# Handing the double-buffered h slots between VectorE and GpSimd by a pre-charged credit semaphore, and peeling the first groups of the TensorE stream

A Trainium2 kernel in raw Bass, reviewed for correctness before it was run.

## The reference

~~~python
import numpy as np
import jax
import jax.numpy as jnp
def _softmax(x, axis=-1):
    return jax.nn.softmax(x, axis=axis)
def _gelu(x):
    return jax.nn.gelu(x, approximate=True)
def _silu(x):
    return jax.nn.silu(x)
def _sigmoid(x):
    return jax.nn.sigmoid(x)
def _layernorm(x, axis=-1, eps=1e-05):
    m = jnp.mean(x, axis=axis, keepdims=True)
    v = jnp.var(x, axis=axis, keepdims=True)
    return (x - m) / jnp.sqrt(v + eps)
def _scatter_add(tgt, idx, src, axis=0):
    return tgt.at[idx].add(src)
def _segment_sum(src, seg, n):
    return jax.ops.segment_sum(src, seg, n)
kernel_name = 'mk_adj_resnorm_d1_adj_r2_e74a3f'
def setup_inputs(seed: int=0):
    np.random.seed(seed)
    _w = jnp.asarray
    def _rec_inputs():
        import jax
        import jax.numpy as jnp
        _gk = jax.random.key(seed)
        x = -0.000929 + 1 * jax.random.normal(jax.random.fold_in(_gk, 1), (8192, 64), jnp.float32)
        _w = (1.0 + jnp.arange(8192, dtype=jnp.float32)) ** (-0.5)
        _w = _w / _w.mean()
        _pij = jnp.clip(0.000488281 * _w[:, None] * _w[None, :], 0.0, 1.0)
        _a = jax.random.uniform(jax.random.fold_in(_gk, 2), (8192, 8192)) < _pij
        _a = jnp.logical_or(_a, jnp.eye(8192, dtype=bool))
        _af = _a.astype(jnp.float32)
        _af = _af * jax.random.uniform(jax.random.fold_in(_gk, 3), (8192, 8192), jnp.float32, 0.05, 1)
        adj = _af
        return (x, adj)
    x, adj = _rec_inputs()
    def _L0_gnn_setup():
        import jax, jax.numpy as jnp
        import numpy as np
        P_DROP = 0.1
        key = jax.random.key(seed)
        k1, k2, k3 = jax.random.split(key, 3)
        N, D = (8192, 64)
        x = jax.random.normal(k1, (N, D), dtype=jnp.float32)
        adj = jax.random.uniform(k2, (N, N), dtype=jnp.float32)
        u = jax.random.uniform(k3, (N, D), dtype=jnp.float32)
        return {'x': x, 'adj': adj, 'u': u}
    _L0_gnn_all = _L0_gnn_setup()
    _L0_gnn_in = {k: v for k, v in _L0_gnn_all.items() if k in ('u',)}
    del _L0_gnn_all
    return {'x': x, 'adj': adj, 'L0_gnn_u': _L0_gnn_in['u']}
def reference(x, adj, L0_gnn_u):
    import jax
    import jax.numpy as jnp
    def _L0_gnn_ref(x, adj, u):
        import jax, jax.numpy as jnp
        import numpy as np
        P_DROP = 0.1
        keep = (u >= P_DROP).astype(x.dtype)
        x_drop = x * keep / (1.0 - P_DROP)
        return jnp.matmul(adj, x_drop)
    x = _layernorm(x + _L0_gnn_ref(x, adj, L0_gnn_u), axis=-1)
    return x
_drawn_inputs = setup_inputs
def setup_inputs(seed=0):
    import zlib
    import numpy as np
    out = dict(_drawn_inputs(seed))
    spreads = {}
    factors = {}
    for name, (base, spread) in spreads.items():
        noise = np.random.default_rng([zlib.crc32(name.encode()), seed]).standard_normal(out[name].shape)
        drawn = base * np.exp(spread * noise) if base else spread * noise
        out[name] = jnp.asarray(drawn.astype(out[name].dtype))
    for name, factor in factors.items():
        out[name] = (out[name] * factor).astype(out[name].dtype)
    return out
~~~

## The kernel before

This version passed the check below.

~~~python
from contextlib import ExitStack
import concourse.bass as bass
from concourse import mybir
F32 = mybir.dt.float32
ALU = mybir.AluOpType
P = 128
Q = 4
B = 32
P_DROP = 0.1
EPS = 1e-5
def build(nc, x, adj, u, out):
    N, D = x.shape
    ROWS = 512
    G = N // ROWS
    KQ = N // Q
    KC = 512
    C = KQ // KC
    J = KC // B
    TH = ROWS // B // 2
    UNITS = 2 * C
    RING = 4
    W = ROWS // P
    LOADED = 16 * Q
    assert G % 2 == 0 and UNITS % RING == 0 and C % 2 == 0 and 2 * D == P
    adj_v = adj.rearrange("(g t r) (q k) -> g q r t k", g=G, r=B, q=Q)
    x_v = x.rearrange("(q k s) d -> q s k d", q=Q, s=B)
    u_v = u.rearrange("(q k s) d -> q s k d", q=Q, s=B)
    x_rows = x.rearrange("(g p w) d -> g p (w d)", g=G, w=W)
    out_rows = out.rearrange("(g p w) d -> g p (w d)", g=G, w=W)
    with ExitStack() as ctx:
        def sb(name, shape):
            return ctx.enter_context(nc.sbuf_tensor(name, shape, F32))
        def psum(name, shape):
            return ctx.enter_context(nc.psum_tensor(name, shape, F32))
        def sem(name):
            return ctx.enter_context(nc.semaphore(name))
        adj_in = sb("adj_in", [P, RING, TH * KC])
        adj_t = sb("adj_t", [P, 2, J * ROWS])
        x_drop = sb("x_drop", [P, C * J, D])
        u_sb = sb("u_sb", [P, C * J, D])
        fold = sb("fold", [P, D])
        sums = sb("sums", [P, ROWS])
        x_res = sb("x_res", [P, 2, W * D])
        h = sb("h", [P, 2, W * D])
        stats = sb("stats", [P, W, 6])
        mean_var = sb("mean_var", [P, 2, W, 2])
        var_eps = sb("var_eps", [P, 2, W])
        neg_half = sb("neg_half", [P, W])
        rstd = sb("rstd", [P, W])
        y = sb("y", [P, 2, W * D])
        acc = [psum(f"acc{i}", [P, 512]) for i in range(2)]
        agg = psum("agg", [P, 512])
        adj_loaded = [sem(f"adj_loaded{i}") for i in range(RING)]
        x_loaded = sem("x_loaded")
        x_dropped = sem("x_dropped")
        unit_turned = sem("unit_turned")
        chunk_used = sem("chunk_used")
        sums_copied = sem("sums_copied")
        agg_ready = sem("agg_ready")
        res_loaded = [sem(f"res_loaded{i}") for i in range(2)]
        h_ready = sem("h_ready")
        stats_ready = sem("stats_ready")
        stats_aggregated = sem("stats_aggregated")
        var_ready = sem("var_ready")
        rstd_ready = sem("rstd_ready")
        centred = sem("centred")
        y_ready = sem("y_ready")
        out_stored = [sem(f"out_stored{i}") for i in range(2)]
        fold_step = sem("fold_step")
        const_ready = sem("const_ready")
        def load_units(eng, quads, g, units, first):
            for n in units:
                if not first or n >= RING:
                    eng.wait_ge(unit_turned, g * UNITS + n - RING + 1)
                c, half = n // 2, n % 2
                for q in quads:
                    dst = adj_in[q * B:(q + 1) * B, n % RING, :].rearrange("p (t k) -> p t k", t=TH)
                    src = adj_v[g, q, :, half * TH:(half + 1) * TH, c * KC:(c + 1) * KC]
                    eng.dma_start(dst, src).then_inc(adj_loaded[n % RING], 16)
        def load_stream(eng, quads):
            load_units(eng, quads, 0, range(2), True)
            for q in quads:
                eng.dma_start(x_drop[q * B:(q + 1) * B, :, :], x_v[q]).then_inc(x_loaded, 16)
                eng.dma_start(u_sb[q * B:(q + 1) * B, :, :], u_v[q]).then_inc(x_loaded, 16)
            load_units(eng, quads, 0, range(2, UNITS), True)
            with eng.Fori(1, G) as g:
                load_units(eng, quads, g, range(UNITS), False)
        block = ctx.enter_context(nc.Block())
        @block.sync
        def _(sp):
            load_stream(sp, (0, 1))
        @block.scalar
        def _(act):
            load_stream(act, (2, 3))
        @block.vector
        def _(dve):
            def turn_units(g, units, first):
                for n in units:
                    c, half = n // 2, n % 2
                    dve.wait_ge(adj_loaded[n % RING], (g * (UNITS // RING) + n // RING + 1) * LOADED)
                    if half == 0 and (not first or c >= 2):
                        dve.wait_ge(chunk_used, g * C + c - 1)
                    src = adj_in[:, n % RING, :].rearrange("p (t j r) -> p t j r", t=TH, j=J)
                    dst = adj_t[:, c % 2, :].rearrange("p (j t r) -> p t j r", j=J, r=B)
                    nc.vector.transpose(dst[:, half * TH:(half + 1) * TH], src).then_inc(unit_turned, 1)
            def copy_sums(g, b):
                dve.wait_ge(chunk_used, (g + 1) * C)
                nc.vector.tensor_copy(sums[:, :], acc[b][:, :]).then_inc(sums_copied, 1)
            def add_residual(g, b):
                dve.wait_ge(agg_ready, g + 1)
                dve.wait_ge(res_loaded[b], (g - b) * 8 + 16)
                if not isinstance(g, int) or g >= 2:
                    dve.wait_ge(y_ready, g - 1)
                nc.vector.scalar_tensor_tensor(out=h[:, b, :], in0=agg[:, 0:W * D], scalar=1.0 / (1.0 - P_DROP),
                                               in1=x_res[:, b, :], op0=ALU.mult, op1=ALU.add).then_inc(h_ready, 1)
            def row_stats(b):
                for w in range(W):
                    nc.vector.bn_stats(out=stats[:, w, :], in_=h[:, b, w * D:(w + 1) * D]).then_inc(stats_ready, 1)
            def aggregate_stats(b):
                for w in range(W):
                    nc.vector.bn_aggr(out=mean_var[:, b, w, :], in_=stats[:, w, :]).then_inc(stats_aggregated, 1)
            def add_eps(b):
                nc.vector.tensor_scalar(var_eps[:, b, :], mean_var[:, b, :, 1], EPS, None, ALU.add).then_inc(var_ready, 1)
            def group(g, b):
                turn_units(g, range(0, 2), False)
                copy_sums(g - 1, 1 - b)
                turn_units(g, range(2, 4), False)
                add_residual(g - 1, 1 - b)
                dve.wait_ge(h_ready, g)
                turn_units(g, range(4, 5), False)
                row_stats(1 - b)
                dve.wait_ge(stats_ready, g * W)
                turn_units(g, range(5, 6), False)
                aggregate_stats(1 - b)
                dve.wait_ge(stats_aggregated, g * W)
                turn_units(g, range(6, 7), False)
                add_eps(1 - b)
                turn_units(g, range(7, UNITS), False)
            turn_units(0, range(2), True)
            dve.wait_ge(x_loaded, 2 * Q * 16)
            for c in range(C):
                steps = slice(c * J, (c + 1) * J)
                nc.vector.scalar_tensor_tensor(out=x_drop[:, steps, :], in0=u_sb[:, steps, :], scalar=P_DROP,
                                               in1=x_drop[:, steps, :], op0=ALU.is_ge,
                                               op1=ALU.mult).then_inc(x_dropped, 1)
            turn_units(0, range(2, UNITS), True)
            group(1, 1)
            with dve.Fori(1, G // 2) as pair:
                group(2 * pair, 0)
                group(2 * pair + 1, 1)
            copy_sums(G - 1, 1)
            add_residual(G - 1, 1)
            dve.wait_ge(h_ready, G)
            row_stats(1)
            dve.wait_ge(stats_ready, G * W)
            aggregate_stats(1)
            dve.wait_ge(stats_aggregated, G * W)
            add_eps(1)
        @block.tensor
        def _(pe):
            def contract(g, b, chunks, first):
                for c in chunks:
                    pe.wait_ge(unit_turned, g * UNITS + 2 * c + 2)
                    if first:
                        pe.wait_ge(x_dropped, c + 1)
                    if c == 0 and not first:
                        pe.wait_ge(sums_copied, g - 1)
                    for j in range(J):
                        half = j % 2
                        last = nc.tensor.matmul(acc[b][half * D:(half + 1) * D, :], x_drop[:, c * J + j, :],
                                                adj_t[:, c % 2, j * ROWS:(j + 1) * ROWS],
                                                start=(c == 0 and j < 2), stop=(c == C - 1 and j >= J - 2))
                    last.then_inc(chunk_used, 1)
            def fold_halves(g):
                pe.wait_ge(sums_copied, g + 1)
                for w in range(W):
                    last = nc.tensor.matmul(agg[:, w * D:(w + 1) * D],
                                            sums[:, :].rearrange("k (p w) -> k w p", w=W)[:, w, :], fold[:, :],
                                            start=True, stop=True)
                last.then_inc(agg_ready, 1)
            def group(g, b):
                contract(g, b, range(0, 1), False)
                if isinstance(g, int) and g == 1:
                    pe.wait_ge(const_ready, 1)
                fold_halves(g - 1)
                contract(g, b, range(1, C), False)
            contract(0, 0, range(C), True)
            group(1, 1)
            with pe.Fori(1, G // 2) as pair:
                group(2 * pair, 0)
                group(2 * pair + 1, 1)
            fold_halves(G - 1)
        @block.gpsimd
        def _(pool):
            def load_residual(g, b, first):
                if not first:
                    pool.wait_ge(h_ready, g - 1)
                pool.dma_start(x_res[:, b, :], x_rows[g]).then_inc(res_loaded[b], 16)
            def normalise(g, b, first):
                pool.wait_ge(var_ready, g + 1)
                nc.gpsimd.tensor_tensor(rstd[:, :], var_eps[:, b, :], neg_half[:, :], ALU.pow).then_inc(rstd_ready, 1)
                if not first:
                    pool.wait_ge(out_stored[b], (g - b) * 8)
                y_rows = y[:, b, :].rearrange("p (w d) -> p w d", w=W)
                nc.gpsimd.tensor_tensor(y_rows, h[:, b, :].rearrange("p (w d) -> p w d", w=W),
                                        mean_var[:, b, :, 0:1].broadcast_to([P, W, D]),
                                        ALU.subtract).then_inc(centred, 1)
                pool.wait_ge(rstd_ready, g + 1)
                pool.wait_ge(centred, g + 1)
                last = nc.gpsimd.tensor_tensor(y_rows, y_rows, rstd[:, :].rearrange("p (w d) -> p w d", d=1).broadcast_to([P, W, D]),
                                               ALU.mult)
                last.then_inc(y_ready, 1)
                pool.wait_ge(y_ready, g + 1)
                pool.dma_start(out_rows[g], y[:, b, :]).then_inc(out_stored[b], 16)
            load_residual(0, 0, True)
            load_residual(1, 1, True)
            nc.gpsimd.memset(fold[:, :], 0.0).then_inc(fold_step, 1)
            nc.gpsimd.memset(neg_half[:, :], -0.5).then_inc(fold_step, 1)
            pool.wait_ge(fold_step, 2)
            nc.gpsimd.affine_select(out=fold[:, :], in_=fold[:, :], compare_op=ALU.not_equal, fill=1.0, base=0,
                                    pattern=[[-1, D]], channel_multiplier=1).then_inc(fold_step, 1)
            pool.wait_ge(fold_step, 3)
            nc.gpsimd.affine_select(out=fold[:, :], in_=fold[:, :], compare_op=ALU.not_equal, fill=1.0, base=-D,
                                    pattern=[[-1, D]], channel_multiplier=1).then_inc(const_ready, 1)
            for b in range(2):
                normalise(b, b, True)
                load_residual(b + 2, b, False)
            with pool.Fori(1, G // 2 - 1) as pair:
                for b in range(2):
                    normalise(2 * pair + b, b, False)
                    load_residual(2 * pair + b + 2, b, False)
            for b in range(2):
                normalise(G - 2 + b, b, False)
            for b in range(2):
                pool.wait_ge(out_stored[b], G // 2 * 16)
def kernel(x, adj, L0_gnn_u):
    import numpy as np
    import concourse.bacc as bacc
    from concourse.bass_utils import run_bass_kernel_spmd
    nc = bacc.Bacc("TRN2", target_bir_lowering=False, num_devices=1)
    arrays, args = {}, []
    for name, a in (("x", x), ("adj", adj), ("u", L0_gnn_u)):
        a = np.ascontiguousarray(a)
        arrays[name] = a
        args.append(nc.dram_tensor(name, a.shape, mybir.dt.from_np(a.dtype), kind="ExternalInput").ap())
    out = nc.dram_tensor("out", x.shape, F32, kind="ExternalOutput").ap()
    build(nc, *args, out)
    r = run_bass_kernel_spmd(nc, [arrays], core_ids=[0])
    return r.results[0]["out"]
~~~

## The change

The change replaces the `y_ready` counter with a credit counter, `h_free`. GpSimd raises it by two at the start, one for each slot of `h`, and by one more each time a group is normalised, so `add_residual` can use the same wait for every group with no special case for the first two. On TensorE, the bank-reuse wait gets its own flag, `bank_used`. Group 1 is written out in line with its one-time `const_ready` wait, leaving `group` as a plain loop body.

~~~diff
--- before.py
+++ after.py
@@ -63,9 +63,9 @@
         stats_aggregated = sem("stats_aggregated")
         var_ready = sem("var_ready")
         rstd_ready = sem("rstd_ready")
         centred = sem("centred")
-        y_ready = sem("y_ready")
+        h_free = sem("h_free")
         out_stored = [sem(f"out_stored{i}") for i in range(2)]
         fold_step = sem("fold_step")
         const_ready = sem("const_ready")
         def load_units(eng, quads, g, units, first):
@@ -108,10 +108,9 @@
                 nc.vector.tensor_copy(sums[:, :], acc[b][:, :]).then_inc(sums_copied, 1)
             def add_residual(g, b):
                 dve.wait_ge(agg_ready, g + 1)
                 dve.wait_ge(res_loaded[b], (g - b) * 8 + 16)
-                if not isinstance(g, int) or g >= 2:
-                    dve.wait_ge(y_ready, g - 1)
+                dve.wait_ge(h_free, g + 1)
                 nc.vector.scalar_tensor_tensor(out=h[:, b, :], in0=agg[:, 0:W * D], scalar=1.0 / (1.0 - P_DROP),
                                                in1=x_res[:, b, :], op0=ALU.mult, op1=ALU.add).then_inc(h_ready, 1)
             def row_stats(b):
                 for w in range(W):
@@ -157,14 +156,14 @@
             dve.wait_ge(stats_aggregated, G * W)
             add_eps(1)
         @block.tensor
         def _(pe):
-            def contract(g, b, chunks, first):
+            def contract(g, b, chunks, first=False, bank_used=True):
                 for c in chunks:
                     pe.wait_ge(unit_turned, g * UNITS + 2 * c + 2)
                     if first:
                         pe.wait_ge(x_dropped, c + 1)
-                    if c == 0 and not first:
+                    if c == 0 and bank_used:
                         pe.wait_ge(sums_copied, g - 1)
                     for j in range(J):
                         half = j % 2
                         last = nc.tensor.matmul(acc[b][half * D:(half + 1) * D, :], x_drop[:, c * J + j, :],
@@ -178,15 +177,16 @@
                                             sums[:, :].rearrange("k (p w) -> k w p", w=W)[:, w, :], fold[:, :],
                                             start=True, stop=True)
                 last.then_inc(agg_ready, 1)
             def group(g, b):
-                contract(g, b, range(0, 1), False)
-                if isinstance(g, int) and g == 1:
-                    pe.wait_ge(const_ready, 1)
+                contract(g, b, range(0, 1))
                 fold_halves(g - 1)
-                contract(g, b, range(1, C), False)
-            contract(0, 0, range(C), True)
-            group(1, 1)
+                contract(g, b, range(1, C))
+            contract(0, 0, range(C), first=True, bank_used=False)
+            contract(1, 1, range(0, 1), bank_used=False)
+            pe.wait_ge(const_ready, 1)
+            fold_halves(0)
+            contract(1, 1, range(1, C))
             with pe.Fori(1, G // 2) as pair:
                 group(2 * pair, 0)
                 group(2 * pair + 1, 1)
             fold_halves(G - 1)
@@ -208,11 +208,12 @@
                 pool.wait_ge(rstd_ready, g + 1)
                 pool.wait_ge(centred, g + 1)
                 last = nc.gpsimd.tensor_tensor(y_rows, y_rows, rstd[:, :].rearrange("p (w d) -> p w d", d=1).broadcast_to([P, W, D]),
                                                ALU.mult)
-                last.then_inc(y_ready, 1)
-                pool.wait_ge(y_ready, g + 1)
+                last.then_inc(h_free, 1)
+                pool.wait_ge(h_free, g + 3)
                 pool.dma_start(out_rows[g], y[:, b, :]).then_inc(out_stored[b], 16)
+            pool.sem_inc(h_free, 2)
             load_residual(0, 0, True)
             load_residual(1, 1, True)
             nc.gpsimd.memset(fold[:, :], 0.0).then_inc(fold_step, 1)
             nc.gpsimd.memset(neg_half[:, :], -0.5).then_inc(fold_step, 1)
~~~

## The check

The check is the build for the chip, then a run in the instruction-level simulator with its race detector on. The run must end, and the outputs must be finite and agree with the reference within bounds. The ways it can end:

A. it passes
B. a data race: two accesses to the same memory (SBUF, PSUM or DRAM) that nothing orders, a PSUM bank conflict among them
C. a semaphore race: a wait that different increments can meet, or an increment or clear that is not ordered with a wait and can change what the wait sees
D. deadlock or hang: instructions wait on each other for ever, whether the build finds the cycle, the simulator stops, or the run times out
E. NaN or inf turns up in an output or on the way
F. wrong values: finite, but they differ from the reference by more than the check allows
G. a read of memory that was never written or still holds another tile's data, or an access out of bounds
H. the build refuses the kernel: no space, an operand or instruction that the hardware rules do not allow, or a check of the builder such as low-precision accumulation
I. the chip stops the program with an error

## The review, before the run

With N = 8192 and D = 64, the constants are G = 16, C = 4, UNITS = 8, J = 16 and W = 4.

**`h_free` arithmetic.** This is the place that deserves the least trust. GpSimd starts with `pool.sem_inc(h_free, 2)`, and each `normalise(g)` adds 1 on its final multiply. After `normalise(g)` completes, the value is g + 3.
- `add_residual(g, b)` overwrites `h[:, b]`, last read by `normalise(g - 2)`. That call leaves the count at g + 1, which is exactly `dve.wait_ge(h_free, g + 1)`.
- Groups 0 and 1 wait for 1 and 2. The initial credit meets both.
- Group 2 waits for 3, which needs `normalise(0)`. Group 15 waits for 16, which needs `normalise(13)`.
- The old wait `y_ready >= g - 1` has simply been shifted by two.

**GpSimd's own wait.** `pool.wait_ge(h_free, g + 3)` comes after the group's own increment, so the store reads a finished `y`. It also keeps the next group's `pow` from overwriting `rstd` while the multiply reads it. In the loop g is `2 * pair + b`, so the values run 5 to 16. The tail uses 17 and 18, and the total is 2 + 16 = 18.

**Can the wrong increment meet a wait?** All increments come from GpSimd. The `sem_inc` is first in its program. The first engine increment needs `var_ready >= 1`, which needs `add_residual(0)`, which needs `h_free >= 1`. So the credit always precedes the engine increments. The skill page "PSUM — Partial Sum Buffer" warns that a sequencer increment does not signal completion of earlier engine work. Here it stands for no earlier work, because both slots really are free.

**`var_eps` and `mean_var`.** For group g their slots are rewritten after `add_residual(g)`, which has waited for `normalise(g - 2)`. All reads in that call precede its last increment: the `pow` by `rstd_ready`, the subtract by `centred`. Safe.

**TensorE peel.** The old `group(1, 1)` waited on `sums_copied` for g - 1 = 0, which is always true. Dropping it through `bank_used=False` loses nothing, since `acc[1]` is fresh. Groups 2 to 15 keep the default and wait `sums_copied >= g - 1`, the copy of group g - 2 out of the same bank. Only group 0 passes `first=True`, so the `x_dropped` waits stay where they were. `contract(1, 1, range(1, C))` has no c = 0. `const_ready` still precedes `fold_halves(0)`. The matmul order and `start`/`stop` flags are unchanged.

**`agg` and `sums`.** `fold_halves(g)` waits for `copy_sums(g)`, which follows `add_residual(g - 1)` and its `dve.wait_ge(h_ready, g)`. `copy_sums(g)` follows `agg_ready >= g`, so `sums` has been read. Safe.

**`x_res` and `y`.** `load_residual(g)` waits `h_ready >= g - 1`, so the read by group g - 2 is over. `y` waits `out_stored[b] >= (g - b) * 8`, which is 16 for groups 2 and 3. Unchanged.

**Deadlock.** The credit waits on nothing. In group g, VectorE turns units 0 and 1. TensorE can then finish chunk 0 and, after `copy_sums(g - 1)`, do `fold_halves(g - 1)`. VectorE next waits for `normalise(g - 3)`, whose `var_eps` was written one VectorE group earlier. There is no cycle.

**Leftovers.** No `y_ready` reference remains, the semaphore count is the same, and register expressions appear only in waits, as before. Numerics, shapes and layouts are untouched.

**Remaining doubt.** One doubt is whether the builder accepts a stand-alone `sem_inc` of 2. The other is whether the race detector accepts one counter fed by both a sequencer instruction and engine completions. The program order and the causal chain above support the second.

A 88%, B 2%, C 4%, D 2%, E 0.5%, F 1%, G 0.5%, H 1.5%, I 0.5%.

Forecast: A

## The result

The version passed the check.

## Why

The pass fits a count that closes exactly. The only new ordering is the credit, and each wait on it that had a counterpart equals the old wait plus two; in `add_residual`, group 0 had none.

**`h` slots.** `pool.sem_inc(h_free, 2)` precedes any engine increment, and each `normalise` adds one on its last multiply, so the count after group g is g + 3. `add_residual(g)` overwrites the slot that `normalise(g - 2)` read, and that call brings the count to g + 1, the value in `dve.wait_ge(h_free, g + 1)`. Groups 0 and 1 are met by the credit. Group 2 needs 3, so it must see `normalise(0)` finish. A wait one lower would be met for group 2 by the credit alone. Even then `h[:, 0]` would stay protected (not run): `dve.wait_ge(res_loaded[b], (g - b) * 8 + 16)` needs the residual load of group g, and GpSimd issues that load after `normalise(g - 2)` has passed its own `h_free` wait. From group 2 on, the `h_free` wait in `add_residual` thus repeats an order the code already has.

**All reads in `normalise` covered by one increment.** The multiply is issued after `pool.wait_ge(rstd_ready, g + 1)` and `pool.wait_ge(centred, g + 1)`. Its increment therefore also stands for the end of the subtract, which reads `h` and `mean_var`, and of the `pow`, which reads `var_eps`.

**The store.** `pool.wait_ge(h_free, g + 3)` is met only after group g's own multiply. Left at the old offset, g + 1, the wait for group 0 would be for 1, which the credit already supplies, and the DMA could read `y` before the multiply had written it (not run). The same wait protects `rstd` from the next group's `pow`. With a credit of 1 and unchanged waits, `normalise(0)` would reach 2 and wait for 3. Every further increment lies behind that wait on GpSimd, so the kernel would hang (not run).

**Order of the two kinds of increment.** The first multiply needs `var_ready`, which needs `add_residual(0)`, which needs `h_free >= 1`, which only the credit can give. The stand-alone increment follows no work it must vouch for, since both slots are empty.

**TensorE peel.** Group 0 keeps `first=True`, hence its `x_dropped` waits. The `const_ready` wait still stands before `fold_halves(0)`. Without it the fold matmul could read `fold` before GpSimd had built it (not run). The old bank wait for group 1 was `sums_copied >= 0`, which nothing can fail, so `bank_used=False` drops no ordering there.

For later groups the bank wait `pe.wait_ge(sums_copied, g - 1)` repeats one that TensorE has already passed. `fold_halves(g - 2)` stands earlier in its stream and waits for `sums_copied >= (g - 2) + 1`, the same number. The peel's bank flag was thus a smaller risk than it looks.

**`agg` and `sums`.** These depend on waits the diff does not touch. `copy_sums(g)` follows `add_residual(g - 1)`, its `agg_ready` wait and `dve.wait_ge(h_ready, g)`. The previous fold has then read `sums`, and VectorE has read `agg`.

The pass also shows that the build takes a stand-alone increment of two, and that the race detector raised nothing on a counter fed in both ways. It does not show how that detector would judge the same counter if the first increment could overtake others. It also says nothing of whether the change alters speed.

## On a chip

The skill page "PSUM — Partial Sum Buffer" says a sequencer instruction's increment does not signal that earlier engine work has completed; by the code, the credit comes first and covers no earlier work, so this should not matter on the chip. No chip run and no timing are shown, so hardware behaviour and any change in speed stay open.

## The review in hindsight

The forecast was right. The deciding step was putting the credit and the increments into one formula, "After `normalise(g)` completes, the value is g + 3", and matching it against both waits on `h_free`. Tracing that the credit must come before any engine increment settled the order of the two kinds of increment; the review still kept the race detector's view of it as a doubt.

There are two slips. One is in the deadlock paragraph. It says of `normalise(g - 3)` that its "`var_eps` was written one VectorE group earlier". `group(g)` runs `add_eps` for g - 1, so the `var_eps` of g - 3 is written in `group(g - 2)`, two groups earlier. The conclusion holds, with more slack than stated. The other is the line that "register expressions appear only in waits, as before": DMA addresses such as `out_rows[g]` and `x_rows[g]` use them too, in both versions.

The review also justified the TensorE bank wait by its own line only. It did not notice that `fold_halves(g - 2)` already waits for the same count on the same engine. Nor did it notice that, from group 2 on, the `res_loaded` wait in `add_residual` already implies the end of `normalise(g - 2)`.

## What to carry to other kernels

When a completion counter becomes a credit counter with a starting value, rewrite every wait on it, the producer's own waits included, and check each against the value just before and just after the increment it is meant to see. A wait left at its old offset can be met by the starting credit and order nothing. Where a stand-alone sequencer increment gives an initial credit, check that it has no earlier engine work to vouch for and that it is ordered before the counter's other increments; to signal finished engine work, attach the increment to the producing instruction. Before calling a wait essential, check whether another wait on the same path already implies it.
